# A change to a kernel

A Trainium2 kernel in raw Bass. Each change is traced through the code before it is run; then its result is given, and at the end why.

## The inputs

From the reference program:

~~~python
kernel_name = 'mk_seq_postln_d1_jaxref_r8_310f0e'
~~~

The reference program's inputs, by name, type and shape:

~~~text
L0_attn_x: float32 [16, 512, 128]
L0_attn_Wq: float32 [128, 128]
L0_attn_Wk: float32 [128, 128]
L0_attn_Wv: float32 [128, 128]
L0_attn_Wo: float32 [128, 128]
L0_attn_G1: float32 [128, 8]
L0_attn_G2: float32 [8, 128]
L0_attn_gamma: float32 [128]
L0_attn_beta: float32 [128]
L0_attn_theta: float32 [16, 1, 8]
L0_ffn_router_w: float32 [8, 128]
L0_ffn_rg: float32 [8, 128, 512]
L0_ffn_ru: float32 [8, 128, 512]
L0_ffn_rd: float32 [8, 512, 128]
L0_ffn_sg: float32 [128, 1024]
L0_ffn_su: float32 [128, 1024]
L0_ffn_sd: float32 [1024, 128]
~~~

## The kernel

This version passes the check below. Parts that the changes do not touch are left out, as marked.

~~~python
import concourse.bass as bass
from concourse import mybir
from contextlib import ExitStack
f32 = mybir.dt.float32
f32r = mybir.dt.float32r
bf16 = mybir.dt.bfloat16
i32 = mybir.dt.int32
u32 = mybir.dt.uint32
ALU = mybir.AluOpType
ACT = mybir.ActivationFunctionType
AX = mybir.AxisListType
P = 128
# ... lines 13 to 20 stand in the diff
SLOTS = E * CAP
RW = D + 3
NT = B * S
NOWHERE = 4.0 * NT
CT = CAP // P
LATE = 5
NB = 6
FIRST_LATE = B - 1 - LATE
EARLY = B - LATE
GROUPS = [(0, 4), (4, 4), (8, 2)]
# ... lines 31 to 36 left out
def build(nc, x, wqk, wvg, g1t, g2, wo, gamma, beta, theta, rwt, rg, ru, rd, sg, su, sd, out):
    x_v = x.rearrange("b (c p) d -> b p c d", p=P)
    out_v = out.rearrange("b (c p) d -> b p c d", p=P)
    ctx = ExitStack()
    with ctx:
        def sb(name, shape, dt=f32):
            return ctx.enter_context(nc.sbuf_tensor(name, shape, dt))
        def sem(name):
            return ctx.enter_context(nc.semaphore(name))
        xg_d = nc.dram_tensor("dispatched_rows", [SLOTS, RW], f32, kind="Internal").ap()
        sum_d = nc.dram_tensor("summed_rows", [NT, D], f32, kind="Internal").ap()
# ... lines 48 to 54 stand in the diff
        bits = sb("bits", [P, 8])
        cosine = sb("cosine", [P, 1])
        iota8 = sb("iota8", [P, 2 * NC, 8])
        eoff = sb("eoff", [P, NC, 8])
        minus_half = sb("minus_half", [P, 8])
        gam = sb("gam", [P, D])
        bet = sb("bet", [P, D])
        empty = sb("empty", [P, CT * RW])
        zeros = sb("zeros", [P, D])
        theta_s = sb("theta_s", [P, 2])
        phase = sb("phase", [P, 2])
        table = sb("table", [P, 2, S])
# ... lines 67 to 69 left out
        xgT_lo = sb("xgT_lo", [P, 2, CAP], f32r)
        we_hi = sb("we_hi", [P, 2, 2, FR], f32r)
        we_lo = sb("we_lo", [P, 2, 2, FR], f32r)
        wqk_hi, wqk_lo = we_hi[:, 1, 0], we_lo[:, 1, 0]
        wvg_hi, wvg_lo = we_hi[:, 1, 1, 0:2 * D], we_lo[:, 1, 1, 0:2 * D]
        warm = sb("warm", [P, 1])
        xin = sb("xin", [P, 2, NC, D])
        xb = sb("xb", [P, 2, NC, D])
        xhi = xgT_hi[:, 1, 0:2 * S].rearrange("p (i n) -> p i n", i=2)
        xlo = xgT_lo[:, 1, 0:2 * S].rearrange("p (i n) -> p i n", i=2)
# ... lines 80 to 89 stand in the diff
        y2 = sb("y2", [P, NC, D])
        pos_n = y2[:].rearrange("p c d -> p (c d)")
        wv = sb("wv", [P, NC, D])
        s1 = sb("s1", [P, NC, D])
        before_f, g1t_s, g2_s = wv[:, 0], s1[0:8, 0], s1[0:8, 1]
        x1 = sb("x1", [P, 2, NC, RW])
        x1T = sb("x1T", [P, S])
        st = sb("st", [P, NC, 6])
        mv = sb("mv", [P, NC, 2])
        mv2 = sb("mv2", [P, NC, 2])
# ... lines 100 to 121 left out
        sf = sb("sf", [P, 2, S])
        xs = empty[:, 0:2 * S].rearrange("p (i c d) -> p i c d", i=2, c=NC)
        def flat(t):
            axes = "abcdef"[:len(t.shape) - 1]
            return t[:].rearrange(f"p {' '.join(axes)} -> p ({' '.join(axes)})")
        xg = flat(QM)[:, 0:2 * CT * RW].rearrange("p (e j d) -> p e j d", e=2, j=CT)
        ye = flat(VP)[:, 0:2 * CT * D].rearrange("p (e j d) -> p e j d", e=2, j=CT)
        wraw = flat(QT).rearrange("p (e g n) -> p e g n", e=2, g=2)
        wd = flat(KT)[:, 0:2 * FR].rearrange("p (e f d) -> p e f d", e=2, f=FR // P)
        he = sb("he", [P, 2, FR // P, S])
# ... lines 132 to 138 stand in the diff
        goal_i = sb("goal_i", [P, 2, CT], i32)
        mv3 = sb("mv3", [P, NB, NC, 2])
        minus_mean = sb("minus_mean", [P, NB, NC])
        rs3 = sb("rs3", [P, NB, NC])
        shift = sb("shift", [P, NB, NC])
        EB2 = ctx.enter_context(nc.psum_tensor("energy_banks", [P, 2, 512], f32))
        banks = [ctx.enter_context(nc.psum_tensor(f"bank{i}", [P, 512], f32)) for i in range(6)]
        PB, OB, SBK, GB, UB = banks[0:2], banks[2], banks[3], banks[4], banks[5]
        EB = [EB2[:, 0], EB2[:, 1], GB, UB]
        ld_w = sem("weights_loaded"); ld_q = sem("wqk_loaded"); ld_g = sem("wv_g1_g2_loaded"); ld_t = sem("theta_loaded"); z_vp = sem("values_cleared"); z_qm = sem("q_by_head_cleared"); ld_x = sem("x_loaded"); c_pool = sem("pool_constants"); c_id = sem("identity")
        c_dve = sem("dve_constants"); c_sin = sem("table_ready"); c_g = sem("g1g2_product"); c_warm = sem("act_table_warm")
        pe_xT = sem("x_transposed")
        pe_qk = sem("qk_projected")
        pe_vg = sem("vg_projected")
# ... lines 153 to 159 stand in the diff
        pe_lg = sem("logits")
        pe_gt = sem("shared_gate")
        pe_up = sem("shared_up")
        pe_dn = sem("shared_down")
        a_x1h = sem("x1hi_ready"); v_x1l = sem("x1lo_ready"); a_sf = sem("shared_silu"); v_h = sem("shared_hidden"); v_xs = sem("shared_added")
        pe_pos = sem("positions")
        a_xhi = sem("xhi_ready"); a_silu = sem("silu_ready"); a_v = sem("v_ready"); a_th = sem("gate_ready")
        a_kt = sem("kt_ready"); a_out = sem("out_copied"); a_x1T = sem("x1T_ready"); a_tw = sem("route_tanh")
        v_xlo = sem("xlo_ready"); v_qk = sem("qk_turned"); v_mask = sem("energies_masked"); v_S = sem("state_masked")
        v_y = sem("gated"); v_bn = sem("stats"); v_ag = sem("moments"); v_ve = sem("variance_eps"); v_ln = sem("ln_steps")
        v_x1 = sem("x1_ready"); v_lg = sem("logits_copied"); v_rt = sem("route_steps"); v_M = sem("choices_ready")
        v_gap = sem("gap_ready"); v_slot = sem("slots_ready"); v_pos = sem("positions_read")
        v_e0 = sem("first_expert_noted"); v_tok = sem("tokens_noted")
        v_M2 = sem("mean_square_steps"); v_P = sem("slot_steps")
        g_xb = sem("x_beta"); g_r1 = sem("rstd1"); g_r2 = sem("rstd2")
        g_sc = sem("rows_dispatched")
        g_qm = (sem("q_by_head_first"), sem("q_by_head_second"))
        sp_x1 = sem("sums_stored"); xs_free = sem("sums_kept")
        e_ld = sem("expert_weights_loaded"); e_ldx = sem("expert_rows_loaded"); e_xT = sem("e_transposed"); e_gt = sem("e_gate"); e_gu = sem("e_up"); e_dn = sem("e_down")
        e_hi = sem("e_xhi"); e_lo = sem("e_xlo"); e_silu = sem("e_silu"); e_h = sem("e_hidden"); e_y = sem("e_copied")
        e_w = sem("e_weights_split"); s_ld = sem("shared_loaded"); s_w = sem("shared_split")
        e_ix = sem("e_goal_steps"); e_goal = sem("e_goals")
        e_sc = (sem("e_scattered_even"), sem("e_scattered_odd"))
        m_ld = [sem(f"m_loaded{i}") for i in range(NB)]; m_st = [sem(f"m_stored{i}") for i in range(NB)]
        m_x1 = sem("m_x1_loaded"); m_x1T = sem("m_x1_transposed"); m_a = sem("m_x1T_ready")
        m_s = sem("m_shift"); sp_x1b = sem("x1_stored")
        m_bn = sem("m_stats"); m_ag = sem("m_moments"); m_ve = sem("m_variance_eps"); m_r = sem("m_rstd"); m_o = sem("m_normed")
        def need(eng, s, value):
            if value > 0:
                eng.wait_ge(s, value)
# ... lines 190 to 203 left out
        def position_bank(b):
            if no_ffn(b):
                return GB[:, 0:8 * NC]
            return SBK[:, P:P + 8 * NC]
# ... lines 208 to 224 left out
        def _(sp):
# ... lines 226 to 228 left out
            for dst, src in [(g1t_s, g1t), (g2_s, g2), (sq[:, 1, 0:D], wvg)]:
                sp.dma_start(dst, src).then_inc(ld_g, 16)
            for dst, src in [(bet[:], beta.rearrange("(o d) -> o d", o=1).broadcast_to([P, D])), (wo_s[:], wo), (rwt_s[:], rwt),
                             (gam[:], gamma.rearrange("(o d) -> o d", o=1).broadcast_to([P, D]))]:
# ... lines 233 to 238 left out
            sp.wait_ge(c_pool, 1)
# ... lines 240 to 247 left out
            def step(b, par):
# ... lines 249 to 256 left out
                    for dst in (sum_b[b - 2], x1_d[n - 1]):
                        sp.dma_start(dst.rearrange("p (c d) -> p c d", c=NC), x1[:, par, :, 0:D]).then_inc(sp_x1b, 16)
                    need(sp, sp_x1b, 32 * n)
                def keep_sum(q):
                    need(sp, v_xs, q + 1)
                    sp.dma_start(sum_b[b - 3], xs[:, 1 - par].rearrange("p c d -> p (c d)")).then_inc(sp_x1, 16)
                    need(sp, sp_x1, 16 * (q + 1))
                    sp.sem_inc(xs_free, 1)
                if shared_turn(b - 1) is not None:
# ... lines 266 to 278 stand in the diff
                    load_weights(0, 0)
                if b == B + 1:
                    sp.wait_ge(g_sc, P * (B + 1))
                    load_rows(0, 0)
                if b == B + 1:
                    keep_sum(EARLY - 1)
            stage1(sp, step)
            sp.wait_ge(e_ldx, 16)
            load_rows(1, 1)
# ... lines 288 to 299 left out
            def load_x1(n):
                need(sp, m_x1T, n - 1)
                sp.dma_start(x1t.rearrange("p c d -> p (c d)"), x1_d[n - 1]).then_inc(m_x1, 16)
# ... lines 303 to 326 left out
        def _(gp):
            g = nc.gpsimd
            g.memset(ident[:], 0.0).then_inc(c_id, 1)
            gp.wait_ge(c_id, 1)
            g.affine_select(out=ident[:], in_=ident[:], compare_op=ALU.not_equal, fill=1.0, base=0,
                            pattern=[[-1, P]], channel_multiplier=1).then_inc(c_id, 1)
            g.memset(zeros[:], 0.0).then_inc(c_pool, 1)
            g.iota(pos_n, [[1, S]], base=0, channel_multiplier=0,
                   allow_small_or_imprecise_dtypes=True).then_inc(c_pool, 1)
            g.memset(bits[:], 1.0).then_inc(c_pool, 1)
            gp.wait_ge(c_pool, 3)
            g.affine_select(out=bits[:], in_=bits[:], compare_op=ALU.is_ge, fill=0.0, base=0,
                            pattern=[[-16, 8]], channel_multiplier=1).then_inc(c_pool, 1)
            gp.wait_ge(c_pool, 4)
            g.affine_select(out=bits[:], in_=bits[:], compare_op=ALU.is_ge, fill=0.0, base=7,
                            pattern=[[16, 8]], channel_multiplier=-1).then_inc(c_pool, 1)
            g.memset(causal[:], 1.0).then_inc(c_pool, 1)
            g.memset(before_f, 1.0).then_inc(c_pool, 1)
            g.memset(ones[:], 1.0).then_inc(c_pool, 1)
            g.memset(headmask[:], 1.0).then_inc(c_pool, 1)
            g.memset(minus_half[:], -0.5).then_inc(c_pool, 1)
            g.memset(seen[:], 0.0).then_inc(c_pool, 1)
            g.iota(iota8[:], [[0, 2 * NC], [1, 8]], base=0, channel_multiplier=0,
# ... lines 350 to 359 stand in the diff
            hm = headmask[:].rearrange("p t (h j) -> p t h j", h=8)
            g.affine_select(out=hm, in_=hm, compare_op=ALU.is_ge, fill=0.0, base=0,
                            pattern=[[0, 2], [-16, 8], [0, 8]], channel_multiplier=1).then_inc(c_pool, 1)
            gp.wait_ge(c_pool, 17)
            g.affine_select(out=hm, in_=hm, compare_op=ALU.is_ge, fill=0.0, base=15,
                            pattern=[[0, 2], [16, 8], [0, 8]], channel_multiplier=-1).then_inc(c_pool, 1)
            g.iota(x1[:, 0, :, D], [[1, NC]], base=-2 * S, channel_multiplier=NC,
                   allow_small_or_imprecise_dtypes=True).then_inc(c_pool, 1)
            g.iota(x1[:, 1, :, D], [[1, NC]], base=-S, channel_multiplier=NC,
                   allow_small_or_imprecise_dtypes=True).then_inc(c_pool, 1)
            g.memset(expert[:], 0.0).then_inc(c_pool, 1)
            gp.wait_ge(c_sin, 1)
            g.memset(VP[:, 1], 0.0).then_inc(c_pool, 1)
            g.memset(empty[:], 0.0).then_inc(c_pool, 1)
            gp.wait_ge(c_pool, 23)
            g.memset(empty[:].rearrange("p (j w) -> p j w", w=RW)[:, :, D:D + 1], NOWHERE).then_inc(c_pool, 1)
            xg_r = xg_d.rearrange("(e p j) d -> e p (j d)", e=E, p=P)
            gp.wait_ge(ld_w, 4 * 16)
            def step(b, par):
                f = b + 1
                if within(b, 1, B):
                    need(gp, v_ve, 2 * b - 1)
                    g.tensor_tensor(rs[:], ve[:], minus_half[:, 0:NC], ALU.pow).then_inc(g_r1, 1)
                if within(b, 1, B):
                    need(gp, v_ve, 2 * b)
                    g.tensor_tensor(rr[:, 1 - par], vq[:], minus_half[:].rearrange("p (a c) -> p a c", a=2),
                                    ALU.pow).then_inc(g_r2, 1)
                if within(b, -1, 14):
                    need(gp, ld_x, 16 * (f + 1))
                    need(gp, v_ln, 8 * (f - 1))
                    g.tensor_tensor(xb[:, 1 - par], xin[:, 1 - par], bet[:].unsqueeze(1).broadcast_to([P, NC, D]),
                                    ALU.add).then_inc(g_xb, 1)
                if b == 1:
                    gp.wait_ge(s_ld, 48)
                    for i in (0, 1):
                        g.tensor_copy(ws_hi[:, i], sraw[i]).then_inc(s_w, 1)
                        gp.wait_ge(s_w, 2 * i + 1)
                        g.tensor_tensor(ws_lo[:, i], sraw[i], ws_hi[:, i].bitcast(f32), ALU.subtract).then_inc(s_w, 1)
                if b in (0, 1):
                    gp.wait_ge(c_pool, 24)
                    gp.wait_ge(g_qm[1], P * (b + 1))
                    for e in range(b * E // 2, (b + 1) * E // 2):
                        gp.dma_start(xg_r[e], empty[:]).then_inc(g_sc, 16)
                if within(b, 2, B + 1):
                    need(gp, g_sc, P * (b - 1))
                    need(gp, v_slot, b - 1)
                    need(gp, v_e0, b - 1)
                    need(gp, v_tok, b - 1)
                    need(gp, a_tw, b - 1)
                    for j in range(2 * NC):
                        g.indirect_dma_start(out=xg_d, out_offset=bass.IndirectOffsetOnAxis(ap=slot[:, par, j:j + 1], axis=0),
                                             in_=x1[:, par, j % NC, :], in_offset=None, bounds_check=SLOTS - 1,
                                             oob_is_err=False).then_inc(g_sc, 16)
            stage1(gp, step)
            gp.wait_ge(pe_vg, 2 * B)
            def split(k, kp):
                for i in (0, 1):
                    need(gp, e_ld, 48 * (k + 1))
                    g.tensor_copy(we_hi[:, kp, i], wraw[:, kp, i]).then_inc(e_w, 1)
                    need(gp, e_w, 4 * k + 2 * i + 1)
# ... lines 420 to 422 left out
            gp.wait_ge(sp_x1, 16 * EARLY)
            gp.wait_ge(sp_x1b, 32 * LATE)
            def step(e, par):
                if within(e, 0, E - 2):
                    split(e + 1, 1 - par)
                need(gp, e_goal, e + 1)
                need(gp, e_sc[1 - par], 8 * CT * (e + par))
                for n, (t0, cnt) in enumerate(GROUPS):
                    need(gp, e_y, 3 * e + n + 1)
# ... lines 432 to 435 left out
            stage2(gp, step)
            def group(g):
                for n in range(FIRST_JOB[g], FIRST_JOB[g] + len(JOBS[g])):
                    i = n % NB
                    need(gp, m_ve, 2 * (n + 1))
                    need(gp, m_o, 4 * (n - NB + 1))
                    nc.gpsimd.tensor_tensor(rs3[:, i], ve[:], minus_half[:, 0:NC], ALU.pow).then_inc(m_r, 1)
                    need(gp, m_r, n + 1)
                    nc.gpsimd.tensor_tensor(shift[:, i], minus_mean[:, i], rs3[:, i], ALU.mult).then_inc(m_s, 1)
            stage3(gp, group)
        @block.scalar
        def _(act):
            a = nc.scalar
            act.wait_ge(c_pool, 1)
            a.activation(warm[:], zeros[:, 0:1], ACT.Silu).then_inc(c_warm, 1)
            def clear(t, count):
                return a.activation(t.rearrange("p (a n) -> p a n", n=P), zeros[:].unsqueeze(1).broadcast_to([P, count // P, P]), ACT.Copy)
            clear(VP[:, 0].rearrange("p c n -> p (c n)"), 4 * 512).then_inc(z_vp, 1)
            def silu(f, par, i):
                need(act, pe_qk, 4 * f + i + 1)
                need(act, v_qk, 4 * f + i - 1)
# ... lines 457 to 459 left out
            def copy_out(b, c, par):
                need(act, pe_av, 4 * b + c + 1)
                need(act, pe_wo, b - 1)
                a.activation(oT[:, par, P * c:P * (c + 1)], OB[:, P * c:P * (c + 1)], ACT.Copy).then_inc(a_out, 1)
            def values(f, par, i):
                need(act, pe_vg, 2 * f + i + 1)
                need(act, pe_av, 4 * (f - 1))
# ... lines 467 to 479 left out
            def step(b, par):
                f, fp = b + 1, 1 - par
                front, core = within(b, -1, 14), within(b, 0, B - 1)
# ... lines 483 to 486 left out
                if b == -1:
                    clear(flat(QM)[:, 0:32 * P], 32 * P).then_inc(z_qm, 1)
# ... lines 489 to 496 left out
                    a.activation(xhi[:, 1], x1T[:], ACT.Copy).then_inc(a_x1h, 1)
                if within(b, 1, B) and not out_first:
                    copy_out(b - 1, 3, 1 - par)
                if front:
                    silu(f, fp, 0)
                shared_silu(b, 0)
                if core:
                    copy_out(b, 0, par)
                shared_silu(b, 1)
# ... lines 506 to 512 stand in the diff
                if b == 0:
                    act.wait_ge(c_pool, 22)
                shared_silu(b, 2)
                if core:
                    copy_out(b, 1, par)
                shared_silu(b, 3)
                if front:
                    silu(f, fp, 2)
                    silu(f, fp, 3)
                shared_silu(b, 4)
                if front:
                    values(f, fp, 0)
                    values(f, fp, 1)
                shared_silu(b, 5)
                if front:
                    for i in (0, 1):
                        need(act, pe_kt, 2 * f + i + 1)
                        need(act, pe_S, NS * (f - 1))
                        a.activation(Kt[:, fp, 2 * i:2 * i + 2], PB[i][:].rearrange("p (c n) -> p c n", c=2),
                                     ACT.Copy).then_inc(a_kt, 1)
                if core:
# ... lines 534 to 545 left out
            def vp_view(par, c):
                v = VP[:, par, c]
# ... lines 548 to 585 left out
            def group(g):
# ... lines 587 to 593 left out
                def shared_silu(f):
                    need(act, pe_gt, 8 * r + f + 1)
                    need(act, v_h, 8 * r + f - 1)
                    a.activation(sf[:, f % 2], (GB[:], EB2[:, 0])[f % 2], ACT.Silu).then_inc(a_sf, 1)
# ... lines 598 to 609 left out
                elif g < LATE - 1:
# ... lines 611 to 614 left out
        def _(dve):
# ... lines 616 to 618 left out
            turns = KT[:, 0]
            def link(ins):
                n_c[0] += 1
                ins.then_inc(c_dve, 1)
                dve.wait_ge(c_dve, n_c[0])
            dve.wait_ge(c_pool, 5)
            link(v.tensor_reduce(cosine[:], bits[:], AX.X, ALU.add))
            link(v.tensor_scalar(phase[:, 0:1], cosine[:], 0.25, None, ALU.mult))
            link(v.tensor_scalar(phase[:, 1:2], cosine[:], 1.5707963267948966, None, ALU.mult))
# ... lines 628 to 635 left out
            link(v.tensor_copy(wvg_hi, sq[:, 1, 0:2 * D]))
            link(v.tensor_tensor(wvg_lo, sq[:, 1, 0:2 * D], wvg_hi.bitcast(f32), ALU.subtract))
            dve.wait_ge(ld_t, 16)
            link(v.tensor_scalar(table[:, 0], pos_n, theta_s[:, 0:1], None, ALU.mult))
            link(v.tensor_scalar(table[:, 1], pos_n, theta_s[:, 1:2], None, ALU.mult))
            link(v.tensor_scalar(turns, table[:], 0.15915494309189535, phase[:, 0:1], ALU.mult, ALU.add))
            link(v.tensor_scalar(turns, turns, MAGIC, None, ALU.add))
            link(v.tensor_scalar(turns, turns, MAGIC, None, ALU.subtract))
            for part in TWO_PI:
                link(v.scalar_tensor_tensor(table[:], turns, -part, table[:], ALU.mult, ALU.add))
            link(v.tensor_scalar(table[:], table[:], phase[:, 1:2], PI_IN, ALU.add, ALU.min))
            link(v.tensor_scalar(table[:], table[:], -PI_IN, None, ALU.max))
            dve.wait_ge(c_pool, 21)
            link(v.tensor_copy(before[:], before_f))
            def turn(f, fp, i):
                dst = QT[:, fp, :, i] if i < 2 else KT[:, fp, i % 2]
                need(dve, a_silu, 4 * f + i + 1)
                if i == 0 and f == 0:
                    dve.wait_ge(c_sin, 1)
                need(dve, pe_av, 4 * (f - 1))
                if i < 2:
                    need(dve, g_qm[1], P * (f - 1))
                activated, angles = sq[:, i % 2], table[:, i % 2]
                if i < 2:
                    activated, angles = (z.rearrange("p (g n) -> p g n", g=2) for z in (activated, angles))
# ... lines 661 to 675 stand in the diff
                    need(dve, pe_dn, q + 1)
                    need(dve, xs_free, q + 1)
                    v.tensor_tensor(xs[:, 1 - par], x1[:, 1 - par, :, 0:D],
                                    UB[:].rearrange("p (c d) -> p c d", c=NC), ALU.add).then_inc(v_xs, 1)
            def shared_hidden(b, f, q=None):
                q = shared_turn(b) if q is None else q
                if q is not None:
                    n = 8 * q + f
                    need(dve, a_sf, n + 1)
                    need(dve, pe_up, n + 1)
                    if f == 0:
                        need(dve, pe_dn, q)
                    v.tensor_tensor(hs[:, f], sf[:, f % 2], UB[:], ALU.mult).then_inc(v_h, 1)
# ... lines 689 to 695 left out
            def scale_x1(b, buf):
# ... lines 697 to 699 left out
                for c in range(NC):
                    v.tensor_scalar(x1[:, buf, c, 0:D], s1[:, c], mv2[:, c, 0:1], rr[:, buf, 0, c:c + 1],
                                    ALU.subtract, ALU.mult).then_inc(v_x1, 1)
                v.tensor_scalar(x1[:, buf, :, D], x1[:, buf, :, D], 2.0 * S, None, ALU.add).then_inc(v_tok, 1)
            def step(b, par):
                f, fp = b + 1, 1 - par
                front = within(b, -1, 14)
                back, route = within(b, 1, B), within(b, 2, B + 1)
# ... lines 708 to 727 left out
                if back:
                    need(dve, pe_wo, b)
                    need(dve, a_th, 2 * b)
                    v.scalar_tensor_tensor(y2[:].rearrange("p c d -> p (c d)"), th[:, 1 - par], 1.0, PB[0][:], ALU.add,
                                           ALU.mult).then_inc(v_y, 1)
# ... lines 733 to 747 left out
                if route:
# ... lines 749 to 756 left out
                    v.tensor_tensor(gapr[:], gap[:], rr[:, par, 1], ALU.mult).then_inc(v_gap, 1)
                    v.tensor_copy(ixf[:].rearrange("p k c -> p c k"), ix8[:, :, 0:2]).then_inc(v_M, 1)
                    need(dve, v_M, 6 * (b - 2) + 1)
                    v.tensor_tensor(oh[:], iota8[:], ixf[:].rearrange("p k c -> p (k c)").unsqueeze(2).broadcast_to([P, 2 * NC, 8]),
# ... lines 761 to 763 left out
                if back:
                    for c in range(NC):
                        v.scalar_tensor_tensor(wv[:, c], y2[:, c], mv[:, c, 0:1], gam[:], ALU.subtract,
                                               ALU.mult).then_inc(v_ln, 1)
# ... lines 768 to 770 left out
                    for c in range(NC):
                        v.scalar_tensor_tensor(s1[:, c], wv[:, c], rs[:, c:c + 1], xb[:, 1 - par, c], ALU.mult,
# ... lines 773 to 780 left out
                if back:
# ... lines 782 to 789 left out
                    v.tensor_tensor(vq[:, 1], vq[:, 1], mv2[:, :, 1], ALU.mult).then_inc(v_M2, 1)
                    need(dve, v_M2, 3 * (b - 1) + 3)
                    v.tensor_scalar(vq[:, 1], vq[:, 1], EPS_RMS, None, ALU.add).then_inc(v_ve, 1)
                if route:
                    need(dve, pe_pos, b - 1)
                    posb = position_bank(b).rearrange("p (c e) -> p c e", c=NC)
                    v.tensor_scalar(over[:], posb, float(CAP), FAR, ALU.is_ge, ALU.mult).then_inc(v_P, 1)
# ... lines 797 to 800 left out
                if route:
# ... lines 802 to 808 left out
                    for k in (0, 1):
                        v.tensor_tensor(pick[:, NC * k:NC * (k + 1)], oh[:, NC * k:NC * (k + 1)], slotv[:],
                                        ALU.mult).then_inc(v_M, 1)
# ... lines 812 to 817 left out
                if back and not no_ffn(b):
# ... lines 819 to 826 left out
            def step(e, par):
                def goals(k, kp):
                    need(dve, e_ldx, 16 * (k + 1))
                    v.tensor_scalar(second[:], xg[:, kp, :, D + 1], expert[:, 0:1], 2.0, ALU.is_equal,
                                    ALU.mult).then_inc(e_ix, 1)
                    need(dve, e_ix, 4 * k + 1)
                    v.scalar_tensor_tensor(second[:], second[:], 1.0, xg[:, kp, :, D + 2], ALU.subtract,
                                           ALU.mult).then_inc(e_ix, 1)
                    v.tensor_scalar(expert[:], expert[:], 1.0, None, ALU.add).then_inc(e_ix, 1)
                    need(dve, e_ix, 4 * k + 3)
                    v.tensor_scalar(share[:, kp], second[:], 0.5, 0.5, ALU.mult, ALU.add).then_inc(e_ix, 1)
# ... lines 838 to 841 left out
                def split(k, kp, groups):
                    for i in groups:
# ... lines 844 to 847 left out
                        cols = slice(P * t0, P * (t0 + n))
                        v.tensor_tensor(xgT_lo[:, kp, cols], PB[(3 * kp + i) % 2][:, 0:P * n],
                                        xgT_hi[:, kp, cols].bitcast(f32), ALU.subtract).then_inc(e_lo, 1)
                def group(n):
                    hp = (n + par) % 2
                    for f in range(4):
# ... lines 854 to 859 left out
                        v.tensor_tensor(he[:, hp, f, 0:w], sq[:, f % 2, 0:w], EB[2 + f % 2][:, 0:w],
                                        ALU.mult).then_inc(e_h, 1)
                def rows(n):
# ... lines 863 to 866 left out
                    v.tensor_tensor(ye[:, par, t0:t0 + cnt], (OB, SBK)[(n + par) % 2][:, 0:P * cnt].rearrange("p (t d) -> p t d", t=cnt),
                                    share[:, par, t0:t0 + cnt].unsqueeze(2).broadcast_to([P, cnt, D]), ALU.mult).then_inc(e_y, 1)
# ... lines 869 to 876 left out
                rows(0)
                group(2)
                rows(1)
                rows(2)
            stage2(dve, step)
            def group(g):
# ... lines 883 to 888 left out
                def spread(n):
# ... lines 890 to 896 left out
                    v.tensor_scalar(minus_mean[:, i], mv3[:, i, :, 0], -1.0, None, ALU.mult).then_inc(m_ve, 1)
                    v.tensor_scalar(ve[:], mv3[:, i, :, 1], EPS, None, ALU.add).then_inc(m_ve, 1)
                def hidden(f):
# ... lines 900 to 904 left out
                    v.tensor_tensor(hs[:, f], sf[:, f % 2], (UB[:], EB2[:, 1])[f % 2], ALU.mult).then_inc(v_h, 1)
# ... lines 906 to 932 left out
        def _(pe):
# ... lines 934 to 939 left out
            def project(f, i):
# ... lines 941 to 944 left out
                elif i == 1:
# ... lines 946 to 948 left out
                elif i == 2:
                    need(pe, a_silu, 4 * f + 1)
                    need(pe, v_y, f - 1)
                else:
                    need(pe, a_silu, 4 * f + 2)
                    need(pe, v_lg, f - 2)
                cols = slice(P * i, P * (i + 1))
                three(PB[bank][:], wqk_hi[:, cols], wqk_lo[:, cols], xhi[:, 0], xlo[:, 0]).then_inc(pe_qk, 1)
            def step(b, par):
# ... lines 958 to 1016 stand in the diff
                        return
                    n = 8 * q + f
                    ff = slice(P * f, P * (f + 1))
                    if f == 0:
                        need(pe, a_x1h, q + 1)
                        need(pe, v_x1l, q + 1)
                        need(pe, s_w, 4)
                        if b == B:
                            need(pe, v_pos, B)
# ... lines 1026 to 1031 left out
                def shared_down(cs, q=None):
                    q = shared_turn(b - 1) if q is None else q
                    if q is None:
                        return
                    need(pe, v_h, 8 * (q + 1))
                    for c in cs:
                        for f in range(8):
                            ins = t.matmul(UB[:, P * c:P * (c + 1)], hs[:, f, P * c:P * (c + 1)], sd_s[:, f],
                                           start=(f == 0), stop=(f == 7))
                    if NC - 1 in cs:
# ... lines 1042 to 1054 stand in the diff
                    need(pe, v_lg, b - 2)
                    for c in range(NC):
                        ins = t.transpose(PB[1][:, P * c:P * (c + 1)], x1[:, par, c, 0:D], ident[:])
                    ins.then_inc(pe_x1T, 1)
                part(0, 0)
                shared_down((0, 1))
                if front:
                    need(pe, ld_x, 16 * (f + 1))
                    need(pe, a_kt, 2 * f)
                    for c in range(NC):
                        ins = t.transpose(PB[0][:, P * c:P * (c + 1)], xin[:, fp, c], ident[:])
                    ins.then_inc(pe_xT, 1)
# ... lines 1067 to 1086 left out
                if back:
                    need(pe, a_out, 4 * b)
# ... lines 1089 to 1092 left out
                    for c in range(NC):
                        ins = t.matmul(PB[0][:, P * c:P * (c + 1)], oT[:, 1 - par, P * c:P * (c + 1)], wo_s[:],
                                       start=True, stop=True)
                    ins.then_inc(pe_wo, 1)
                if route:
                    need(pe, a_x1T, b - 1)
                    need(pe, a_silu, 4 * last(b + 1) + 2)
                    for c in range(NC):
                        ins = t.matmul(PB[1][:, 8 * c:8 * c + 8], x1T[:, P * c:P * (c + 1)], rwt_s[:], start=True, stop=True)
                    ins.then_inc(pe_lg, 1)
# ... lines 1103 to 1110 left out
                if front:
                    for i in (0, 1):
# ... lines 1113 to 1115 left out
                        for c in (0, 1):
                            tok = slice(P * (2 * i + c), P * (2 * i + c + 1))
                            ins = three_r(PB[i][:, 256 * c:256 * c + 256], tok)
                        ins.then_inc(pe_vg, 1)
                part(3, 0)
                shared_pair(5)
                if front:
                    need(pe, v_qk, 4 * f + 4)
                    for i in (0, 1):
                        need(pe, a_v, 4 * f + 2 * i + 2)
                        need(pe, a_th, 2 * f + i + 1)
                        for c in (0, 1):
                            for half in (0, 1):
                                ins = t.transpose(PB[i][:, 256 * c + P * half:256 * c + P * half + P],
                                                  KT[:, fp, half, P * (2 * i + c):P * (2 * i + c + 1)], ident[:])
                        ins.then_inc(pe_kt, 1)
                part(3, 1)
                if route:
                    need(pe, v_M, 6 * (b - 2) + 3)
                    need(pe, v_S, NS * (last(b) + 1))
# ... lines 1136 to 1138 left out
                    t.matmul(o.rearrange("p (c e) -> p c e", c=NC), ones[:], seen[:].unsqueeze(1).broadcast_to([P, NC, 8]),
# ... lines 1140 to 1146 left out
                if b == B + 1:
                    for f in TILES_B1:
                        shared_pair(f, EARLY - 1)
                shared_pair(7)
                if b >= B:
                    for f in (TILES_B, TILES_END)[b - B]:
                        shared_pair(f, EARLY - 1)
                    if b == B + 1:
                        shared_down(range(NC), EARLY - 1)
            def three_r(dst, tok):
# ... lines 1157 to 1164 stand in the diff
                need(pe, m_x1, 16 * n)
                for c in range(NC):
                    ins = t.transpose(PB[1][:, P * c:P * (c + 1)], x1t[:, c], ident[:])
                ins.then_inc(m_x1T, 1)
            def step(e, par):
                def turn_rows(k, kp, groups):
                    need(pe, e_ldx, 16 * (k + 1))
                    for i in groups:
                        t0, n = GROUPS[i]
                        bank = (3 * kp + i) % 2
                        need(pe, e_lo, 3 * k + i - 1)
                        for c in range(n):
                            ins = t.transpose(PB[bank][:, P * c:P * (c + 1)], xg[:, kp, t0 + c, 0:D], ident[:])
                        ins.then_inc(e_xT, 1)
                def gate_up(n):
                    cols = slice(P * GROUPS[n][0], P * (GROUPS[n][0] + GROUPS[n][1]))
# ... lines 1181 to 1184 left out
                    for f in range(4):
                        need(pe, e_h, 12 * e + 4 * n + f - 1)
                        ff = slice(P * f, P * (f + 1))
# ... lines 1188 to 1190 left out
                def down(n):
# ... lines 1192 to 1194 left out
                    for c in range(GROUPS[n][1]):
                        for f in range(4):
                            ins = t.matmul((OB, SBK)[hp][:, P * c:P * (c + 1)], he[:, hp, f, P * c:P * (c + 1)],
                                           wd[:, par, f], start=(f == 0), stop=(f == 3))
                    ins.then_inc(e_dn, 1)
# ... lines 1200 to 1215 left out
            def group(g):
# ... lines 1217 to 1221 left out
                for f in range(8):
                    n = 8 * r + f
                    ff = slice(P * f, P * (f + 1))
                    need(pe, a_sf, n - 1)
                    three((GB[:], EB2[:, 0])[f % 2], ws_hi[:, 0, ff], ws_lo[:, 0, ff], xhi[:, 1], xlo[:, 1]).then_inc(pe_gt, 1)
# ... lines 1227 to 1229 left out
                    three((UB[:], EB2[:, 1])[f % 2], ws_hi[:, 1, ff], ws_lo[:, 1, ff], xhi[:, 1], xlo[:, 1]).then_inc(pe_up, 1)
# ... lines 1231 to 1233 left out
                for c in range(NC):
                    for f in range(8):
                        if c == 0 and f == 7:
                            need(pe, v_h, 8 * (r + 1))
                        ins = t.matmul(UB[:, P * c:P * (c + 1)], hs[:, f, P * c:P * (c + 1)], sd_s[:, f],
                                       start=(f == 0), stop=(f == 7))
                ins.then_inc(pe_dn, 1)
            stage3(pe, group)
def kernel(**inputs):
# ... lines 1243 to 1248 left out
    def doubled(w):
        w = w.reshape(D, 2, H // 2, 1, HD)
        return _np.broadcast_to(w, (D, 2, H // 2, 2, HD)).reshape(D, 2 * P)
    theta = _np.broadcast_to(d["theta"].reshape(2, H // 2, 1, HD), (2, H // 2, 2, HD)).reshape(2, P).T
    arrays = {
        "x": x, "wqk": _np.concatenate([doubled(d["Wq"]), doubled(d["Wk"])], axis=1), "wv": d["Wv"],
        "g1t": d["G1"].T, "g2": d["G2"], "wo": d["Wo"], "gamma": d["gamma"], "beta": d["beta"], "theta": theta,
        "rwt": d["router_w"].T, "rg": d["rg"], "ru": d["ru"], "rd": d["rd"], "sg": d["sg"], "su": d["su"], "sd": d["sd"],
# ... lines 1257 to 1260 left out
    args.append(nc.dram_tensor("out_x", (B, S, D), _mybir.dt.float32, kind="ExternalOutput").ap())
# ... lines 1262 to 1264 left out
~~~

## The check

Each version is built for the chip and then run in the instruction-level simulator with its race detector on. The run must end, and the outputs must be finite and agree with the reference within bounds. A version can fail by a data race, a semaphore race, a deadlock, NaN or inf, wrong values, a read of memory that it has not written, or a refusal by the build. The simulator fills memory that was never written with NaN and refuses most reads of bytes that still belong to an earlier tile.

## Change 1, to the kernel above

~~~diff
--- before.py
+++ after.py
@@ -13,8 +13,7 @@
 D = 128
 B, S = 16, 512
 NC = S // P
-T = 64
-NS = S // T - 1
+NS = NC - 1
 H, HD = 16, 8
 E, FR, FS = 8, 512, 1024
 CAP = int(1.25 * B * S / E)
@@ -48,7 +47,7 @@
         sum_b = sum_d.rearrange("(b p c) d -> b p (c d)", b=B, p=P)
         x1_d = nc.dram_tensor("x1_rows", [LATE, P, NC * D], f32, kind="Internal").ap()
         ident = sb("ident", [P, P])
-        causal = sb("causal", [P, T])
+        causal = sb("causal", [P, P])
         before = sb("before", [P, P], bf16)
         ones = sb("ones", [P, P], bf16)
         headmask = sb("headmask", [P, 2, 64])
@@ -80,10 +79,10 @@
         sq = sb("sq", [P, 2, S])
         QT = sb("QT", [P, 2, 2, 2, 2 * P])
         KT = sb("KT", [P, 2, 2, S])
-        QM = sb("QM", [P, 2, 2, 2, 2, 4, P])
+        QM = sb("QM", [P, 2, 2, 2, 4, P])
         Kt = sb("Kt", [P, 2, NC, 256])
         VP = sb("VP", [P, 2, NC, 512])
-        EM = sb("EM", [P, 2, 2, 8, T])
+        EM = sb("EM", [P, 2, 2, 2, 4, P])
         SM = sb("SM", [P, NS, 128])
         oT = sb("oT", [P, 2, S])
         th = sb("th", [P, 2, S])
@@ -132,7 +131,7 @@
         sraw = [flat(he)[:, 0:FS], flat(he)[:, FS:2 * FS]]
         hs = flat(he).rearrange("p (f n) -> p f n", n=S)
         ac = flat(QM)[:, 0:NB * NC * P].rearrange("p (i c d) -> p i c d", i=NB, c=NC)
-        x1t = flat(QM)[:, 60 * P:64 * P].rearrange("p (c d) -> p c d", c=NC)
+        x1t = flat(QM)[:, 24 * P:28 * P].rearrange("p (c d) -> p c d", c=NC)
         expert = sb("expert", [P, 1])
         second = sb("second", [P, CT])
         share = sb("share", [P, 2, CT])
@@ -153,7 +152,6 @@
         pe_kt = sem("k_by_token")
         pe_E = sem("energies")
         pe_S = sem("state_summed")
-        pe_av0 = sem("first_block_out")
         pe_av = sem("attention_out")
         pe_wo = sem("wo_projected")
         pe_x1T = sem("x1_transposed")
@@ -266,13 +264,13 @@
                     keep_sum(shared_turn(b - 1))
                 if within(b, -1, 14):
                     if b == -1:
-                        sp.wait_ge(z_qm, 2)
+                        sp.wait_ge(z_qm, 1)
                     need(sp, v_qk, 4 * b + 6)
-                    need(sp, pe_E, 8 * b)
                     for g2 in (0, 1):
+                        need(sp, pe_E, 16 * b + 8 * g2 + 8)
                         for h in range(8):
                             rows = slice(16 * h, 16 * h + 16)
-                            sp.dma_start(QM[rows, 1 - par, g2, :, :, h % 4].rearrange("p t c n -> p (t c) n"),
+                            sp.dma_start(QM[rows, g2, :, :, h % 4].rearrange("p t c n -> p (t c) n"),
                                          QT[rows, 1 - par, g2].rearrange("p t (c n) -> p (t c) n", c=2)).then_inc(g_qm[g2], 16)
                 if b == B:
                     sp.wait_ge(pe_av, 4 * B)
@@ -350,10 +348,9 @@
                    allow_small_or_imprecise_dtypes=True).then_inc(c_pool, 1)
             g.iota(eoff[:], [[0, NC], [CAP, 8]], base=0, channel_multiplier=0,
                    allow_small_or_imprecise_dtypes=True).then_inc(c_pool, 1)
-            for n, rows in ((13, slice(0, T)), (14, slice(T, P))):
-                gp.wait_ge(c_pool, n)
-                g.affine_select(out=causal[rows], in_=causal[rows], compare_op=ALU.is_ge, fill=0.0, base=0,
-                                pattern=[[1, T]], channel_multiplier=-1).then_inc(c_pool, 1)
+            gp.wait_ge(c_pool, 14)
+            g.affine_select(out=causal[:], in_=causal[:], compare_op=ALU.is_ge, fill=0.0, base=0,
+                            pattern=[[1, P]], channel_multiplier=-1).then_inc(c_pool, 1)
             gp.wait_ge(c_pool, 15)
             g.affine_select(out=before_f, in_=before_f, compare_op=ALU.is_gt, fill=0.0, base=0,
                             pattern=[[1, P]], channel_multiplier=-1).then_inc(c_pool, 1)
@@ -506,7 +503,6 @@
                 if front:
                     silu(f, fp, 1)
                 if b == -1:
-                    clear(flat(QM)[:, 32 * P:64 * P], 32 * P).then_inc(z_qm, 1)
                     act.wait_ge(c_dve, 18)
                     a.activation(table[:], table[:], ACT.Sin).then_inc(c_sin, 1)
                     act.wait_ge(z_vp, 1)
@@ -661,15 +657,15 @@
                 v.tensor_tensor(dst, activated, angles, ALU.mult).then_inc(v_qk, 1)
             def mask(b, par, c, i):
                 if within(b, 0, B - 1):
-                    need(dve, pe_E, 8 * b + 2 * c + i + 1)
-                    need(dve, pe_av, 4 * b + c - 1)
-                    v.tensor_tensor(EM[:, c % 2, i], EB2[:, i].rearrange("p (h n) -> p h n", h=8),
-                                    causal[:].unsqueeze(1).broadcast_to([P, 8, T]), ALU.mult).then_inc(v_mask, 1)
-                    k = 2 * c + i
-                    if k < NS:
-                        need(dve, pe_S, NS * b + k + 1)
-                        need(dve, pe_av, 4 * (b - 1) + (k + 1) // 2 + 1)
-                        v.tensor_tensor(SM[:, k], SBK[:, 0:128], headmask[:].rearrange("p t n -> p (t n)"),
+                    for r in (0, 1):
+                        need(dve, pe_E, 16 * b + 4 * c + 2 * i + r + 1)
+                        need(dve, pe_av, 4 * b + c - 1)
+                        v.tensor_tensor(EM[:, c % 2, i, r], EB2[:, r].rearrange("p (h n) -> p h n", h=4),
+                                        causal[:].unsqueeze(1).broadcast_to([P, 4, P]), ALU.mult).then_inc(v_mask, 1)
+                    if i == 0 and c < NS:
+                        need(dve, pe_S, NS * b + c + 1)
+                        need(dve, pe_av, 4 * (b - 1) + c + 2)
+                        v.tensor_tensor(SM[:, c], SBK[:, 0:128], headmask[:].rearrange("p t n -> p (t n)"),
                                         ALU.mult).then_inc(v_S, 1)
             def shared_add(par, q):
                 if q is not None:
@@ -958,59 +954,45 @@
                 f, fp = b + 1, 1 - par
                 front, core = within(b, -1, 14), within(b, 0, B - 1)
                 back, route = within(b, 1, B), within(b, 2, B + 1)
-                def energies(c):
+                def energies(c, i):
+                    if c == 0 and i == 0:
+                        need(pe, v_qk, 4 * b + 4)
+                    if c % 2 == 0 and i == 0:
+                        need(pe, g_qm[c // 2], P * (b + 1))
+                    need(pe, v_mask, 16 * b + 4 * c + 2 * i)
+                    for r in (0, 1):
+                        rows = slice(64 * r, 64 * r + 64)
+                        t.matmul(EB2[:, r], KT[rows, par, i, P * c:P * (c + 1)],
+                                 QM[rows, c // 2, i, c % 2], start=True, stop=True).then_inc(pe_E, 1)
+                def state(c):
+                    if c == NS:
+                        return
                     if c == 0:
-                        need(pe, v_qk, 4 * b + 4)
-                    if c % 2 == 0:
-                        need(pe, g_qm[c // 2], P * (b + 1))
-                    need(pe, v_mask, 8 * b + 2 * c)
-                    for t2 in (0, 1):
-                        for s in (0, 1):
-                            tok = slice(T * s, T * (s + 1))
-                            for r in (0, 1):
-                                rows = slice(64 * r, 64 * r + 64)
-                                ins = t.matmul(EB2[T * s:T * (s + 1), r, 256 * t2:256 * t2 + 256],
-                                               KT[rows, par, t2, P * c + T * s:P * c + T * (s + 1)],
-                                               QM[rows, par, c // 2, t2, c % 2, :, tok], start=True, stop=True)
-                                if t2 == 1 and s == 1:
-                                    ins.then_inc(pe_E, 1)
-                def state(c, i):
-                    k = 2 * c + i
-                    if k == NS:
-                        return
-                    if k == 0:
                         need(pe, a_kt, 2 * b + 2)
                         need(pe, a_v, 4 * b + 4)
                         if b <= FIRST_LATE + 2:
                             need(pe, v_pos, b)
-                    need(pe, v_S, NS * b + k)
-                    tok = slice(T * i, T * (i + 1))
+                    need(pe, v_S, NS * b + c)
                     for half in (0, 1):
-                        ins = t.matmul(SBK[:, T * half:T * half + T], Kt[tok, par, c, P * half:P * half + P],
-                                       v_rows(par, c, half, tok), start=(k == 0 and half == 0), stop=True,
+                        ins = t.matmul(SBK[:, 64 * half:64 * half + 64], Kt[:, par, c, P * half:P * half + P],
+                                       v_rows(par, c, half), start=(c == 0 and half == 0), stop=True,
                                        skip_group_check=True)
                     ins.then_inc(pe_S, 1)
-                def attend(b, par, c, s):
-                    if s == 0:
-                        need(pe, a_out, 4 * b + c)
-                        need(pe, v_S, NS * b + 2 * c)
-                        need(pe, v_mask, 8 * b + 2 * c + 2)
-                    else:
-                        need(pe, v_S, NS * b + 2 * c + 1)
-                        need(pe, pe_av0, 4 * b + c + 1)
-                    tok = slice(P * c + T * s, P * c + T * (s + 1))
-                    keys = slice(T * s, T * (s + 1))
-                    k = 2 * c + s
+                def attend(b, par, c):
+                    need(pe, a_out, 4 * b + c)
+                    need(pe, v_S, NS * b + c)
+                    need(pe, v_mask, 16 * b + 4 * c + 4)
+                    tok = slice(P * c, P * (c + 1))
                     for half in (0, 1):
-                        if k > 0:
-                            t.matmul(OB[T * half:T * half + T, tok], SM[:, k - 1, T * half:T * half + T],
-                                     QT[:, par, c // 2, half, P * (c % 2) + T * s:P * (c % 2) + T * (s + 1)], start=True, stop=False)
+                        if c > 0:
+                            t.matmul(OB[64 * half:64 * half + 64, tok], SM[:, c - 1, 64 * half:64 * half + 64],
+                                     QT[:, par, c // 2, half, P * (c % 2):P * (c % 2) + P], start=True, stop=False)
                     for i in range(4):
                         for j in range(4):
                             h = 4 * j + i
-                            ins = t.matmul(OB[32 * j:32 * j + 32, tok], VP[keys, par, c, 32 * h:32 * h + 32],
-                                           EM[keys, c % 2, h % 8 // 4, h // 8 * 4 + h % 4], start=(k == 0 and i == 0), stop=(i == 3))
-                    ins.then_inc((pe_av0, pe_av)[s], 1)
+                            ins = t.matmul(OB[32 * j:32 * j + 32, tok], VP[:, par, c, 32 * h:32 * h + 32],
+                                           EM[:, c % 2, h // 8, h % 8 // 4, h % 4], start=(c == 0 and i == 0), stop=(i == 3))
+                    ins.then_inc(pe_av, 1)
                 def shared_pair(f, q=None):
                     q = shared_turn(b) if q is None else q
                     if q is None:
@@ -1042,13 +1024,13 @@
                         ins.then_inc(pe_dn, 1)
                 def part(c, s):
                     if core:
+                        energies(c, s)
                         if s == 0:
-                            energies(c)
-                        state(c, s)
-                    if c > 0 and core:
-                        attend(b, par, c - 1, s)
-                    elif c == 0 and back:
-                        attend(b - 1, 1 - par, 3, s)
+                            state(c)
+                    if s == 1 and c > 0 and core:
+                        attend(b, par, c - 1)
+                    elif s == 1 and c == 0 and back:
+                        attend(b - 1, 1 - par, 3)
                 def turn_x1():
                     need(pe, v_x1, 4 * (b - 1))
                     need(pe, a_kt, 2 * last(b) + 2)
@@ -1157,8 +1139,8 @@
                 t.matmul(dst, xhi[:, 0, tok], wvg_hi, start=True, stop=False)
                 t.matmul(dst, xhi[:, 0, tok], wvg_lo, start=False, stop=False)
                 return t.matmul(dst, xlo[:, 0, tok], wvg_hi, start=False, stop=True)
-            def v_rows(par, c, half, tok):
-                v = VP[tok, par, c]
+            def v_rows(par, c, half):
+                v = VP[:, par, c]
                 return bass.AP(tensor=v.tensor, offset=v.offset + 256 * half, ap=[list(v.ap[0]), [128, 2], [40, 4], [1, 8]])
             stage1(pe, step)
             def turn_late(n):
~~~

### Trace

1. Hunks in order.
 - `NS = NC - 1` gives 3 (was 7), and `T` is gone.
 - `causal` becomes [P, P].
 - `QM` loses its parity axis: 2·2·2·4·128 = 4096 = 32P elements per partition (was 64P). `EM` becomes [P, 2, 2, 2, 4, P].
 - `x1t` moves to 24P:28P of `QM`.
 - `pe_av0` is removed.
 - SP: the `z_qm` wait goes from 2 to 1, and the `pe_E` wait moves inside the g2 loop as `16 * b + 8 * g2 + 8`.
 - Pool: two `affine_select` on halves of `causal`, with waits 13 and 14, become one with wait 14.
 - ACT: the second `clear` of `QM` is removed.
 - DVE: `mask` gets an r loop, and `SM` is written only at i == 0.
 - PE: `energies(c, i)`, `state(c)`, `attend(b, par, c)`, `part` and `v_rows` are rewritten for 128-token chunks.

2. Views on the smaller `QM`. `ac` covers 24·128 = 3072 elements, `x1t` covers 3072 to 3584, and `xg` covers 2·10·131 = 2620. All lie inside 4096, and `x1t` meets neither of the others. `clear(flat(QM)[:, 0:32 * P], 32 * P)` covers all of it with one increment, so `z_qm` ≥ 1 is right.

3. Can SP overwrite the single `QM` while PE still reads it? Each `energies(c, i)` increments `pe_E` twice, so 4 per chunk and 16 per batch. Group g2 = 0 serves chunks 0 and 1, which makes 16b + 8; g2 = 1 ends at 16b + 16. At b = -1 the values are -8 and 0, and `need` skips them. At b = 0 they are 8 and 16, at b = 14 they are 232 and 240. PE waits for `g_qm[c // 2]` at `P * (b + 1)` before reading. Eight DMAs of 16 make 128 per batch and group, so the overwrite is ordered both ways.

4. Pool constants. The wait constant changed with the number of increments, so `c_pool` is counted from the start:
 - `zeros` 1, `pos_n` 2, `bits` 3; `gp.wait_ge(c_pool, 3)` fits.
 - First select on `bits` 4; the wait for 4 fits. Second select 5, which is DVE's `dve.wait_ge(c_pool, 5)`.
 - `causal` 6, `before_f` 7, `ones` 8, `headmask` 9, `minus_half` 10, `seen` 11, `iota8` 12, `eoff` 13.

5. Does the old code agree with 13? Its loop waited for 13, made 14, waited for 14, made 15. Then `gp.wait_ge(c_pool, 15)` and `before_f` make 16; the first select on `hm` makes 17, and `gp.wait_ge(c_pool, 17)` fits. After that come `hm` 18, two `x1` iotas 19 and 20, `expert` 21, `VP[:, 1]` 22, `empty` 23 (the wait for 23 fits) and `NOWHERE` 24 (the wait for 24 fits). Every later wait, including ACT's 22 and DVE's 21, matches. So 13 is the right count after `eoff`, and no other contributor is needed.

6. The new code after `eoff` is `gp.wait_ge(c_pool, 14)`, followed by the `causal` select that itself would raise the count to 14. Can anything else raise it? All Pool lines between `zeros` and this wait are printed, the diff adds no `c_pool` increment on another engine, and the totals in step 5 leave no room for a hidden one. The semaphore stops at 13 and the Pool queue stops at this wait. This does not depend on timing.

7. Would it be only this wait? The removed iteration also took one increment away. Even past the wait, `causal` would be 14, `before_f` 15, the first `hm` select 16, and `gp.wait_ge(c_pool, 17)` would stand one short. The waits for 23 and 24 have the same deficit.

8. What does the stop hold up? DVE sits at `dve.wait_ge(c_pool, 21)` before `before`, in front of its steps. Pool never reaches `g_xb` or `g_sc`. SP's `sp.wait_ge(c_pool, 1)` passes, but the outputs need attention results that need DVE. No engine can release Pool, so the run cannot end.

9. Remaining places, briefly. Energies: `EB2[:, r]` is 512 fp32, one bank, and the row tiles at 0 and 64 go to different banks, so the Trainium skill's warning about different row tiles writing one PSUM bank is respected. The wait `v_mask` at 16b + 4c + 2i covers all earlier masks of those banks.

10. Head order: head 8i + 4r + m is written to `EM[:, c % 2, i, r]` slot m and read as `h // 8, h % 8 // 4, h % 4`, which agree. The causal select keeps query - key ≥ 0, with keys on partitions, matching `KT` as the stationary operand.

11. State: `SM[c]` waits for `pe_av` at 4(b-1) + c + 2, which is the attend of chunk c + 1 that read it last. `attend` for chunk c needs `v_S` at 3b + c, so `SM[c - 1]` is there. For c = 0 the i == 0 matmul of each quadrant starts the group; otherwise the two `SM` matmuls do. These lines are consistent.

12. `mask(b, par, 3, 1)` now needs energies issued in `part(3, 1)`, behind PE's wait for `v_qk` at 4f + 4. The DVE lines that place this mask are left out, so this is undecided.

13. Weighing: the attention rewrite holds where printed, and step 12 is only possible. The `c_pool` wait for 14 with 13 increments ahead of it is certain, occurs in the preamble and comes before any data could be wrong. The forecast is that Pool will wait for ever and the run will not end.

Verdict before the run: it deadlocks (chance of passing: 2 in 100).

### Result

The version deadlocked.

~~~text
DeadlockException: Deadlock detected!
simulate(): machine quiescent with 17 timeline(s) still parked — deadlock:
  core 0 I-1710: parked on SemWait { wait: SyncWait { sync_type: semaphore, id: 141, ant_name: Some("qk_turned"), wait_mode: sem_ge_imm, wait_value: Some(1), wait_reg: None }, receive_overhead_ns: 8 }
  core 0 I-3385: parked on SemWait { wait: SyncWait { sync_type: semaphore, id: 107, ant_name: Some("pool_constants"), wait_mode: sem_ge_imm, wait_value: Some(21), wait_reg: None }, receive_overhead_ns: 7 }
  core 0 I-664: parked on SemWait { wait: SyncWait { sync_type: semaphore, id: 107, ant_name: Some("pool_constants"), wait_mode: sem_ge_imm, wait_value: Some(14), wait_reg: None }, receive_overhead_ns: 35 }
[cut]
~~~

## Trying a fix

Steps 4 to 7 found it: I-664 is Pool parked on `pool_constants` for 14 with 13 made, I-3385 is DVE's wait for 21. Making the causal select in two column halves restores the fifteenth increment and leaves every later count, printed or left out, unchanged. The message is cut.

~~~diff
--- before.py
+++ after.py
@@ -349,7 +349,8 @@
             g.iota(eoff[:], [[0, NC], [CAP, 8]], base=0, channel_multiplier=0,
                    allow_small_or_imprecise_dtypes=True).then_inc(c_pool, 1)
-            gp.wait_ge(c_pool, 14)
-            g.affine_select(out=causal[:], in_=causal[:], compare_op=ALU.is_ge, fill=0.0, base=0,
-                            pattern=[[1, P]], channel_multiplier=-1).then_inc(c_pool, 1)
+            for n, lo in ((13, 0), (14, 64)):
+                gp.wait_ge(c_pool, n)
+                g.affine_select(out=causal[:, lo:lo + 64], in_=causal[:, lo:lo + 64], compare_op=ALU.is_ge, fill=0.0, base=lo,
+                                pattern=[[1, 64]], channel_multiplier=-1).then_inc(c_pool, 1)
             gp.wait_ge(c_pool, 15)
             g.affine_select(out=before_f, in_=before_f, compare_op=ALU.is_gt, fill=0.0, base=0,
~~~

The wait for 13 passes after `eoff`; the halves make 14 and 15, so the waits for 15, 17, 21, 22, 23 and 24 fit again. Base 64 on the second half keeps query minus key at or above 0. No space is added. The main risk is a second fault in the attention order: the last mask of a chunk row may stand before turns that PE awaits, as step 12 left undecided. Chance of passing: 62 in 100.

The patched version passed the check.

The pass confirms that the waits on `c_pool` can again be met, and it clears the forecast's worry about the last mask in the simulator; the patched version was not run on a chip. The patch cures the fault. It gives up the merging of the two selects: Pool issues one more `affine_select` and one more wait, while `causal` stays [P, P]. The printed code shows no other place to mend.

## Why change 1 failed

The rule comes from the code: a `wait_ge` is met only if enough increments reach the semaphore, and none of those that it needs may stand behind it on the same queue. Before the change, each of the loop's two waits stood after exactly the increments it named: the thirteen from `zeros` to `eoff`, the two selects on `bits` among them, for the first, and those with the first `causal` select for the second.

The `qk_turned` wait for 1 is likely ACT's `silu` for f = 0, i = 2, which needs DVE's first turn.

A chip would hang too, since the Trainium skill's page on debugging hangs names unsatisfiable semaphore waits as a cause.

The trace in hindsight. The forecast of a deadlock was right. Step 6 decided it, on the counts of steps 4 and 5, which hold when recounted.

Step 7 is false in "`before_f` 15, the first `hm` select 16": `causal` would make 14, and `gp.wait_ge(c_pool, 15)` would stop Pool there before the `before_f` select. The shortfall of one is right otherwise.

Step 12 rested on left-out DVE lines; the patched version keeps the attention rewrite, so no deadlock comes from it in the simulator.

To carry over. When a change adds, merges or removes instructions that increment a counting semaphore, recount from the first increment and check every later wait on it, on each engine, starting with any wait that stands before its own increment.
